# A change to a kernel

A Trainium2 kernel in raw Bass. Each change is traced through the code before it is run; then its result is given, and at the end why.

## The inputs

From the reference program:

~~~python
kernel_name = 'mk_gps_d1_gnn_r32_48c606'
~~~

The reference program's inputs, by name, type and shape:

~~~text
x: float32 [3125, 256]
src: int32 [50000]
dst: int32 [50000]
L0_gnn_W: float32 [256, 256]
L0_gnn_b: float32 [256]
L0_gnn_a_src: float32 [1, 8, 32]
L0_gnn_a_trg: float32 [1, 8, 32]
L0_mix_w_qkv: float32 [768, 256, 5]
L0_mix_bn_gamma: float32 [768]
L0_mix_bn_beta: float32 [768]
L0_mix_w_dw: float32 [768, 1, 5]
L0_mix_w_pw: float32 [768, 32, 1]
L0_mix_w_res: float32 [256, 512, 1]
L0_mix_b_res: float32 [256]
L0_ffn_Wr: float32 [256, 8]
L0_ffn_br: float32 [8]
L0_ffn_W1: float32 [8, 256, 256]
L0_ffn_b1: float32 [8, 256]
L0_ffn_g1: float32 [8, 256]
L0_ffn_be1: float32 [8, 256]
L0_ffn_m1: float32 [8, 256]
L0_ffn_v1: float32 [8, 256]
L0_ffn_W2: float32 [8, 256, 256]
L0_ffn_b2: float32 [8, 256]
L0_ffn_g2: float32 [8, 256]
L0_ffn_be2: float32 [8, 256]
L0_ffn_m2: float32 [8, 256]
L0_ffn_v2: float32 [8, 256]
L0_ffn_Wo: float32 [8, 256, 256]
L0_ffn_bo: float32 [8, 256]
~~~

## The kernel

This version passes the check below. Parts that the changes do not touch are left out, as marked.

~~~python
import math
from contextlib import ExitStack
import numpy as np
import concourse.bass as bass
from concourse import mybir
F32 = mybir.dt.float32
F32R = mybir.dt.float32r
BF16 = mybir.dt.bfloat16
I32 = mybir.dt.int32
I16 = mybir.dt.int16
ALU = mybir.AluOpType
ACT = mybir.ActivationFunctionType
AX = mybir.AxisListType
P = 128
N = 3125
E = 50000
F = 256
KC = F // P
H = 8
DH = F // H
NT = -(-N // P)
LASTN = N - (NT - 1) * P
NPAD = NT * P
HW = F + 2 * H
ROW = F + H
XP = F + 2
C2 = 768
MC = C2 // P
OC = 512
NX = 8
LN_EPS, BN_EPS, FBN_EPS, ATT_EPS, GAT_EPS = 1e-5, 1e-5, 1e-3, 1e-15, 1e-10
MIN_NORM = 1e-15
MAXNORM = float(np.float32(1.0 - 1e-5))
ATANH_MAX = math.atanh(MAXNORM)
SLOPE = 0.2
EC = 12
EG = EC * P
NG = -(-E // EG)
LASTE = E - (NG - 1) * EG
REST, PART = divmod(LASTE, P)
CHUNKS = [EC] * (NG - 1) + [-(-LASTE // P)]
TSHIFT = P.bit_length() - 1
PAD_DST = -1000000
SLOTS = 5
ROUNDS = 3 * -(-NT // 2)
EXPS = ROW
ROWC = 384
XT = 8
MIX0 = 2
LEAD = 2
PARTS = 3
XS = 12
BLOCKS = 7
BLOCK_TILES = [NT // BLOCKS + (i < NT % BLOCKS) for i in range(BLOCKS)]
FIRST_TILE = [sum(BLOCK_TILES[:b]) for b in range(BLOCKS)]
STEPS = [(e, i) for i in range(BLOCKS) for e in range(2)] + [(e, i) for e in range(2, NX) for i in range(BLOCKS)]
RAMP = 2 * BLOCKS
FIRST_STEP = {e: STEPS.index((e, 0)) for e in range(NX)}
LAST_STEP = {e: STEPS.index((e, BLOCKS - 1)) for e in range(NX)}
SPLIT = {FIRST_STEP[e] - 2 + m: (e, m) for e in range(2, NX) for m in range(3)}
HALVES = [[(t, min(2, FIRST_TILE[b] + BLOCK_TILES[b] - t)) for t in range(FIRST_TILE[b], FIRST_TILE[b] + BLOCK_TILES[b], 2)]
          for b in range(BLOCKS)]
NA = 16
PAIRS = [(t, min(2, NT - t)) for t in range(0, NT, 2)]
MAXB = 512
def columns(b):
    left = N - FIRST_TILE[b] * P
    return min(BLOCK_TILES[b] * P, left + left % 2)
def cut(start, size):
    return slice(start, start + size) if isinstance(start, int) else bass.ds(start, size)
def need(eng, sem, count):
    if count > 0:
        eng.wait_ge(sem, count)
class Chain:
    def __init__(self, eng, sem):
        self.eng, self.sem, self.n = eng, sem, 0
    def link(self, ins):
        ins.then_inc(self.sem, 1)
        self.n += 1
        self.eng.wait_ge(self.sem, self.n)
def program(nc, a, out):
    with ExitStack() as ctx:
        def sb(name, shape, dt=F32):
            return ctx.enter_context(nc.sbuf_tensor(name, shape, dt))
        def sem(name):
            return ctx.enter_context(nc.semaphore(name))
        table = nc.dram_tensor("projected_rows", [NPAD, ROW], F32, kind="Internal").ap()
        ranges = nc.dram_tensor("group_ranges", [2 * NG], I32, kind="Internal").ap()
        firsts = nc.dram_tensor("group_firsts", [2 * NG], I32, kind="Internal").ap()
        dst16 = nc.dram_tensor("targets16", [NG * EG], I16, kind="Internal").ap()
        bank = [ctx.enter_context(nc.psum_tensor(f"bank{i}", [P, 512], F32)) for i in range(8)]
        b_q, b_k, b_v, b_o, b_z, b_hte = bank[:6]
        b_seg = bank[6:8]
        with ExitStack() as late:
            def late_sb(name, columns_, dt=F32R):
                return late.enter_context(nc.sbuf_tensor(name, [P, columns_], dt))
# ... lines 97 to 104 left out
        FRH, FRL = (b[:, :].rearrange("p (k n) -> p k n", k=KC) for b in (frh_all, frl_all))
# ... lines 106 to 110 left out
        with ExitStack() as early_stack:
            def early_sb(name, columns_, dt=F32):
                return early_stack.enter_context(nc.sbuf_tensor(name, [P, columns_], dt))
# ... lines 114 to 118 left out
        FM = sb("feat_rows", [P, KC, NPAD])
        mixed = FM[:, :, :].rearrange("p c (t n) -> p t c n", n=P)
        ACC = sb("sums", [P, NT + 1, ROW])
        G = [sb(f"G{i}", [P, EC, ROW]) for i in range(SLOTS)]
        tt_odd = sb("TT_odd", [P, EC * ROW])
        oh = [sb(f"oh{i}", [P, EC, P]) for i in range(2)]
        ohT = [sb(f"ohT{i}", [P, EG], BF16) for i in range(2)]
        dstb = [sb(f"dstb{i}", [P, EG], I16) for i in range(2)]
        U = sb("U", [P, 2, 3, OC])
# ... lines 128 to 131 left out
        TT = [b[:, 0:2 * MC * P].rearrange("p (c n) -> p c n", c=MC) for b in (tt_all, tt_odd)]
# ... lines 133 to 148 left out
        key = sb("key", [P, NG, EC])
        rng_i = sb("rng_i", [NG, 6], I32)
        tab = sb("tab", [1, NG, 2], I32)
# ... lines 152 to 211 left out
        S = ohf[1][:, 0:2 * XP].rearrange("p (k n) -> p k n", k=KC)
        kbuf = [U[:, i, 0, :] for i in range(2)]
        vbuf = [U[:, i, 1, :] for i in range(2)]
        qbuf = [U[:, i, 2, :] for i in range(2)]
# ... lines 216 to 244 left out
        def exps(par, chunks=EC):
            return b_seg[par][:, EXPS:EXPS + chunks * H].rearrange("p (c h) -> p c h", c=chunks)
        def rounds_of(t):
            if t == -1:
                return (0,), (1, 2)
            first_ = 3 * (t // 2 + 1)
            both = ((first_,), (first_ + 1,)) if t % 2 == 0 else ((first_ + 2,), ())
            return tuple(tuple(r for r in slot if r < ROUNDS) for slot in both)
        def round_of(r):
            pair, part = divmod(r, 3)
            start = 2 * pair * P
            return pair, range(2 * part, 2 * part + 2), start, min(2 * P, NPAD - start)
        def tiles_of(b):
            return range(FIRST_TILE[b], FIRST_TILE[b] + BLOCK_TILES[b])
        def outputs_of(b):
            for j in range(-(-columns(b) // P)):
                size = min(P, columns(b) - j * P)
                yield j, slice(j * P, j * P + size), bank[4 + j // 2][0:size, (j % 2) * F:(j % 2 + 1) * F]
        block = ctx.enter_context(nc.Block())
        @block.sync
        def _(sp):
# ... lines 266 to 302 left out
            sp.wait_ge(s["rng_out"], 48)
            sp.dma_start(tab[:, :, :], ranges.rearrange("(a g c) -> a g c", a=1, c=2)).then_inc(s["rng_in"], 16)
            sp.dma_start(first_i, firsts[None, 0:NG].broadcast_to([P, NG])).then_inc(s["rng_in"], 16)
            sp.dma_start(firstm_i, firsts[None, NG:2 * NG].broadcast_to([P, NG])).then_inc(s["rng_in"], 16)
            def targets(g):
                edges = CHUNKS[g] * P
                need(sp, s["dstb_free"], g - 1)
                sp.dma_start(dstb[g % 2][:, 0:edges], dst16[g * EG:g * EG + edges][None, :].broadcast_to([P, edges])).then_inc(dstl[g % 2], 16)
# ... lines 311 to 316 left out
            def weights(e):
                for m, w in enumerate(("W1", "W2", "Wo")):
                    src = a[w][e:e + 1].rearrange("e (k p) f -> p (e k) f", p=P)
                    sp.dma_start(raw[e % 2][:, m], src).then_inc(w_raw[e % 2], 16)
# ... lines 321 to 353 left out
        def _(pool):
            g = nc.gpsimd
            chain = Chain(pool, s["gchain"])
            g.memset(x_in[:, NT - 1, 0:F], 0.0).then_inc(s["x_pad"], 1)
            g.memset(src_l[:, NG - 1, :], 0).then_inc(s["edge_fill"], 1)
# ... lines 359 to 361 left out
            g.memset(ip[:, 1:MC + 1, :], 0.0).then_inc(s["consts"], 1)
            chain.link(g.memset(ident[:, :], 0.0))
            g.iota(row_i, pattern=[[1, P]], base=0, channel_multiplier=0).then_inc(s["consts"], 1)
            g.iota(col_i[:, :], pattern=[[0, 1]], base=0, channel_multiplier=1).then_inc(s["consts"], 1)
# ... lines 366 to 369 left out
            def gather(grp):
# ... lines 371 to 376 left out
                need(pool, s["seg_ready"], grp - LEAD)
                for c in range(CHUNKS[grp]):
                    if c == 5:
                        need(pool, s["hte_ready"], grp - LEAD + 2)
# ... lines 381 to 393 left out
        def _(act):
            A = nc.scalar
            chain = Chain(act, s["achain"])
            act.wait_ge(s["rsq_in"], 1)
            A.activation(nd["t0"], nd["t1"], ACT.Sqrt).then_inc(s["rsq_out"], 1)
            act.wait_ge(s["rsq_in"], 2)
            A.activation(nd["n"], nd["n2"], ACT.Sqrt).then_inc(s["rsq_out"], 1)
            act.wait_ge(s["rsq_in"], 3)
            A.activation(nd["t1"], nd["t0"], ACT.Ln).then_inc(s["rsq_out"], 1)
            act.preload_act_table_set("natural_log_exp_and_others")
            act.wait_ge(s["wa_mm"], 1)
# ... lines 405 to 409 left out
            act.wait_ge(s["exs_in"], 1)
            A.activation(b_z[:, 0:NT * H].rearrange("p (t h) -> p t h", h=H), exr[:, :, :], ACT.Exp, bias=negc[:, 0:1]).then_inc(s["exs_out"], 1)
            act.wait_ge(s["cov_mm"], 1)
            for m in range(KC):
                A.copy(S[:, m, 0:F + 1], bank[m][:, 0:F + 1]).then_inc(s["s_copied"], 1)
            def exponentials(g):
                ch, par = CHUNKS[g], g % 2
                act.wait_ge(s["zl_ready"], g + 1)
                A.activation(G[g % SLOTS][:, 0:ch, F:ROW], zed[par][:, 0:ch, :], ACT.Exp, bias=negc[:, 0:1])
                if g >= 2:
                    act.wait_ge(s["acc_done"], g - 1)
                    act.wait_ge(s["g_free"], g - 1)
                A.activation(exps(par, ch), zed[par][:, 0:ch, :], ACT.Exp, bias=negc[:, 0:1]).then_inc(s["exp_done"], 1)
            def out_features(t):
                act.wait_ge(s["o_tr"], t + 1)
                A.copy(oT[:, :], b_o[:, :]).then_inc(s["oT_ready"], 1)
                A.activation(vbuf[t % 2], qbuf[t % 2], ACT.Square, accum_out=nd["no2"][:, t:t + 1]).then_inc(s["no2_ready"], 1)
            def squares(t):
                for m in range(3):
                    act.wait_ge(s["u_mm"], 3 * t + m + 1)
                    if m == 1:
                        A.activation(kbuf[t % 2], b_k[:, :], ACT.Relu)
                    need(act, s["u_evac"], 3 * t + m - 1)
                    A.activation(spill[(3 * t + m) % 2], bank[m][:, :], ACT.Square, accum_out=sq3[t % 2][:, m:m + 1]).then_inc(s["u_evac"], 1)
            def epsilon(t):
                e = epsr[t % 2]
                act.wait_ge(s["fsq_ready"], t + 1)
                need(act, s["no2_ready"], t - 1)
                chain.link(A.activation(e[:, 0:1], nd["fsq"][:, t:t + 1], ACT.Ln))
                chain.link(A.activation(e[:, 1:2], e[:, 0:1], ACT.Exp, scale=0.5, bias=lneps[:, 0:1]))
                A.activation(vbuf[t % 2], b_v[:, :], ACT.Identity, bias=e[:, 1:2]).then_inc(s["eps_ready"], 1)
            def batch_norm(r):
                pair, chunks, _, cols = round_of(r)
                act.wait_ge(s["z_mm"], r + 1)
                for i, c in enumerate(chunks):
                    ins = A.activation(TT[pair % 2][:, c, 0:cols], b_z[:, i * 256:i * 256 + cols], ACT.Relu,
                                       bias=baff[:, 1, c:c + 1], scale=baff[:, 0, c:c + 1])
                ins.then_inc(s["z_evac"], 1)
            def mixed_out(t):
                act.wait_ge(s["r_mm"], t + 1)
                A.copy(mixed[:, t], b_o[:, 0:F].rearrange("p (c n) -> p c n", c=KC)).then_inc(s["mixed_ready"], 1)
            def norms(t):
                act.wait_ge(s["ft_ready"], t + 1)
                need(act, s["nf2_ready"], t)
                A.activation(nspill[:, 0:F].rearrange("p (c n) -> p c n", c=KC), mixed[:, t], ACT.Square,
                             accum_out=nd["nf2"][:, t:t + 1]).then_inc(s["nf2_ready"], 1)
            def split_weights(e, m):
                ends = ("h1_mm", KC), ("h2_mm", KC), ("y_mm", 1)
                act.wait_ge(w_raw[e % 2], 48 * (e // 2 + 1))
                if e < 2:
                    act.wait_ge(s["g_free"], NG - 3)
                else:
                    act.wait_ge(s[ends[m][0]], ends[m][1] * (LAST_STEP[e - 2] + 1))
                A.copy(ew[:, e % 2, 0, m], raw[e % 2][:, m]).then_inc(s["w_hi"], 1)
            def scale_in(tiles):
                chain.link(A.activation(nd["t1"][:, tiles], nd["t0"][:, tiles], ACT.Ln))
                A.activation(nd["rs"][:, tiles], nd["t1"][:, tiles], ACT.Exp, scale=-0.5).then_inc(s["rsq_out"], 1)
            exponentials(0)
            act.wait_ge(s["rsq_in"], 4)
            chain.link(A.activation(tiny[:, 12:18], tiny[:, 6:12], ACT.Ln))
            A.activation(tiny[:, 18:24], tiny[:, 12:18], ACT.Exp, scale=-0.5).then_inc(s["rsq_out"], 1)
            act.wait_ge(s["baff_ready"], 1)
            for g in range(NG):
# ... lines 473 to 496 left out
                if g == NT + MIX0 + 1:
                    act.wait_ge(s["faff_in"], 1)
                    chain.link(A.activation(ftmp[:, :, :], fvec[:, 4:10:5, :], ACT.Ln))
                    A.activation(faff[:, 0:4:2, :], ftmp[:, :, :], ACT.Exp, scale=-0.5).then_inc(s["faff_out"], 1)
                    A.copy(wrh[:, :, :], wr[:, :, :]).then_inc(s["wr_hi"], 1)
                    for tt in range(NA, NT):
                        norms(tt)
                    act.wait_ge(s["th_in"], 1)
                    chain.link(A.activation(nd["t1"], nd["t0"], ACT.Ln))
                    A.activation(nd["ff"], nd["t1"], ACT.Exp, scale=-0.5).then_inc(s["rsq_out"], 1)
                if g == NT + MIX0 + 2:
                    act.wait_ge(s["th_in"], 2)
# ... lines 509 to 514 left out
            def rstd(b):
                act.wait_ge(s["rstd_in"], b + 1)
                cols = slice(FIRST_TILE[b], FIRST_TILE[b] + BLOCK_TILES[b])
                chain.link(A.activation(nd["t2"][:, cols], nd["t1"][:, cols], ACT.Ln))
                A.activation(nd["rstd"][:, cols], nd["t2"][:, cols], ACT.Exp, scale=-0.5).then_inc(s["rstd_out"], 1)
            def norm2(b):
                act.wait_ge(s["xs2_in"], b + 1)
                for t in tiles_of(b):
                    A.activation(ACC[:, t, 0:F].rearrange("p (c n) -> p c n", c=KC), mixed[:, t], ACT.Identity,
                                 bias=nd["nb"][:, t:t + 1], scale=nd["rstd"][:, t:t + 1]).then_inc(s["xs2_ready"], 1)
            def features2(t, n, half):
                act.wait_ge(s["tr2_done"], t + n)
                A.copy(FRH[:, :, t * P:(t + n) * P].rearrange("p k (t n) -> p k t n", n=P),
                       bank[6 + half][:, 0:n * F].rearrange("p (t k n) -> p k t n", k=KC, n=P)).then_inc(s["frh_ready"], n)
            def softmax(b):
                act.wait_ge(s["sm_in"], b + 1)
                tiles = slice(FIRST_TILE[b], FIRST_TILE[b] + BLOCK_TILES[b])
                A.activation(gate[:, tiles, :], gate[:, tiles, :], ACT.Exp).then_inc(s["sm_out"], 1)
            def hidden(n, layer):
                (e, b), par = STEPS[n], n % 2
                cols = columns(b)
                mm, done, hi, lo = (s[f"h{layer + 1}_{x}"] for x in ("mm", "r", "hi", "lo"))
                for m in range(KC):
# ... lines 538 to 540 left out
                    j = e * KC + m
                    A.activation(hid[layer][:, m, 0:cols], bank[2 * layer + m][:, 0:cols], ACT.Relu, bias=faff[:, 2 * layer + 1, j:j + 1],
                                 scale=faff[:, 2 * layer, j:j + 1]).then_inc(done, 1)
                if layer == 0:
                    need(act, s["h2_mm"], (n - 1) * KC)
# ... lines 546 to 549 left out
            def features_of(b):
                for half, (t, n) in enumerate(HALVES[b]):
                    features2(t, n, half)
# ... lines 553 to 580 left out
        def _(pe):
            T = nc.tensor
# ... lines 583 to 590 left out
            def turn(t):
                pe.wait_ge(s["xs_ready"], t + 1)
                need(pe, s["fs_ready"], t - 1)
                for c in range(KC):
                    ins = T.transpose(bank[t % 2][:, c * P:(c + 1) * P], x_in[:, t, c * P:(c + 1) * P], ident[:, :])
                ins.then_inc(s["tr_done"], 1)
            def project(t):
                pe.wait_ge(s["fs_ready"], t + 1)
                need(pe, s["hp_ready"], t - 3)
                for c in range(KC):
                    ins = T.matmul(bank[2 + t % 4][:, 0:HW], FM[:, c, t * P:(t + 1) * P], wx[:, c, :], start=(c == 0), stop=(c == KC - 1))
                ins.then_inc(s["proj_mm"], 1)
# ... lines 603 to 627 left out
            def spread():
                pe.wait_ge(s["s_copied"], 2)
                for m in range(KC):
                    for o, w in ((bank[2 + m][:, 0:512], slice(0, 512)), (bank[m][:, 0:256], slice(512, C2))):
                        for k in range(KC):
                            ins = T.matmul(o, S[:, k, m * P:(m + 1) * P], wqkv[:, k, w], start=(k == 0), stop=(k == KC - 1))
                ins.then_inc(s["sw_mm"], 1)
            def variances():
                pe.wait_ge(s["prod_ready"], 1)
                for c in range(MC):
                    for m in range(KC):
                        T.matmul(b_z[:, c:c + 1], prod[:, m, c * P:(c + 1) * P], ones[:, 0:1], start=(m == 0), stop=(m == KC - 1))
                    for m in range(KC):
                        ins = T.matmul(b_z[:, 8 + 2 * c:10 + 2 * c], wqkv[:, m, c * P:(c + 1) * P], dk[:, m, :], start=(m == 0), stop=(m == KC - 1))
                ins.then_inc(s["var_mm"], 1)
# ... lines 643 to 646 left out
            def per_edge(g):
                par, w = g % 2, PARTS * H
                for c in range(CHUNKS[g]):
                    ins = T.matmul(b_hte[:, c * w:(c + 1) * w], ohT[par][:, c * P:(c + 1) * P], hsel[par][:, :], start=True, stop=True)
                return ins
            def targets(g):
                pe.wait_ge(s["win_ready"], g + 1)
                need(pe, s["zl_ready"], g)
                per_edge(g).then_inc(s["hte_ready"], 1)
            def sums_of(g):
                ch = CHUNKS[g]
                for c in range(ch):
                    ins = T.matmul(b_seg[g % 2][:, 0:ROW], oh[g % 2][:, c, :], G[g % SLOTS][:, c, :], start=(c == 0), stop=(c == ch - 1))
                return ins
            later = {}
            def more_targets(g):
                more = later[g] = pe.value_load(tab[0:1, g:g + 1, 1], min_val=0, max_val=NPAD // P)
                with pe.If(more > 0):
                    with pe.Fori(0, more) as w:
                        done = pe.snap(turns_a)
                        pe.wait_ge(s["xoT"], done + 1)
                        per_edge(g).then_inc(s["xhte"], 1)
                        pe.reg_add(turns_a, turns_a, 1)
            def more_sums(g):
                more = later.pop(g)
                with pe.If(more > 0):
                    with pe.Fori(0, more) as w:
                        done = pe.snap(turns_b)
                        pe.wait_ge(s["xoh"], done + 1)
                        sums_of(g).then_inc(s["xseg"], 1)
                        pe.reg_add(turns_b, turns_b, 1)
            def sums(g):
                pe.wait_ge(s["msg_ready"], g + 1)
                need(pe, s["acc_done"], g - 1)
                sums_of(g).then_inc(s["seg_ready"], 1)
            def channels(r):
                _, chunks, start, cols = round_of(r)
                if r == 0:
                    pe.wait_ge(s["baff_ready"], 1)
                need(pe, s["z_evac"], r)
                for i, c in enumerate(chunks):
                    for k in range(KC):
                        ins = T.matmul(b_z[:, i * 256:i * 256 + cols], wqkv[:, k, c * P:(c + 1) * P], FM[:, k, start:start + cols],
                                       start=(k == 0), stop=(k == KC - 1))
                ins.then_inc(s["z_mm"], 1)
            def u_rows(t):
                pe.wait_ge(s["z_evac"], 3 * (t // 2 + 1))
                need(pe, s["o_ready"], t)
                need(pe, s["u_evac"], 3 * t)
                for m in range(3):
                    for h in range(2):
                        c = 2 * m + h
                        ins = T.matmul(bank[m][:, h * 256:(h + 1) * 256], TT[t // 2 % 2][:, c, t % 2 * P:(t % 2 + 1) * P], ip[:, 0:c + 2:c + 1, :], start=True, stop=True)
                    ins.then_inc(s["u_mm"], 1)
            def out_features(t):
                pe.wait_ge(s["o_ready"], t + 1)
                need(pe, s["mixed_ready"], t)
                for c in range(4):
                    ins = T.transpose(b_o[:, c * P:(c + 1) * P], qbuf[t % 2][:, c * P:(c + 1) * P], ident[:, :])
                ins.then_inc(s["o_tr"], 1)
            def mixed_out(t):
                pe.wait_ge(s["oT_ready"], t + 1)
                for c in range(4):
                    half, src = divmod(c, 2)
                    ins = T.matmul(b_o[:, 0:F], oT[:, c * P:(c + 1) * P], wres[:, 2 * src + half, :], start=(c == 0), stop=(c == 3))
                ins.then_inc(s["r_mm"], 1)
# ... lines 713 to 743 left out
            def turn2(t, n, half, b):
                pe.wait_ge(s["xs2_ready"], t + n)
                need(pe, s["frl_ready"], FIRST_TILE[b])
                if half == 1:
                    need(pe, s["sm_in"], b)
                for j in range(n):
                    for c in range(KC):
                        ins = T.transpose(bank[6 + half][:, j * F + c * P:j * F + (c + 1) * P], ACC[:, t + j, c * P:(c + 1) * P], ident[:, :])
                ins.then_inc(s["tr2_done"], n)
            def scores(b):
                pe.wait_ge(s["frl_ready"], FIRST_TILE[b] + BLOCK_TILES[b])
                if b == 0:
                    pe.wait_ge(s["wr_lo"], 1)
                for j, t in enumerate(tiles_of(b)):
                    rows = slice(t * P, (t + 1) * P)
                    o = bank[7][:, j * NX:(j + 1) * NX]
                    for k in range(KC):
                        T.matmul(o, FRH[:, k, rows], wrh[:, k, :], start=(k == 0), stop=False)
                        T.matmul(o, FRH[:, k, rows], wrl[:, k, :], start=False, stop=False)
                        ins = T.matmul(o, FRL[:, k, rows], wrh[:, k, :], start=False, stop=(k == KC - 1))
                ins.then_inc(s["lg_mm"], 1)
            def split_product(out_, lh, ll, rh, rl, k):
                T.matmul(out_, lh, rh, start=(k == 0), stop=False)
                T.matmul(out_, lh, rl, start=False, stop=False)
                return T.matmul(out_, ll, rh, start=False, stop=(k == KC - 1))
            def weights(e, m):
                pe.wait_ge(s["w_hi"], 3 * e + m + 1)
                pe.wait_ge(s["w_lo"], 3 * e + m + 1)
# ... lines 772 to 800 left out
            def third(n):
                (e, b), par = STEPS[n], n % 2
                if b == 0:
                    weights(e, 2)
                pe.wait_ge(s["h2_hi"], n + 1)
                pe.wait_ge(s["h2_lo"], n + 1)
                need(pe, s["y_add"], n)
                for j, nodes_, y in outputs_of(b):
                    for k in range(KC):
                        ins = split_product(y, hidh[1][par][:, k, nodes_], hidl[1][par][:, k, nodes_], ew[:, e % 2, 0, 2, k, :], ew[:, e % 2, 1, 2, k, :], k)
                ins.then_inc(s["y_mm"], 1)
# ... lines 812 to 829 left out
            def turns_of(b):
                for half, (t, n) in enumerate(HALVES[b]):
                    turn2(t, n, half, b)
# ... lines 833 to 851 left out
        def _(dve):
            V = nc.vector
            link = Chain(dve, s["vchain"]).link
            def newton(y, v, tmp):
                link(V.tensor_tensor(tmp, y, y, ALU.mult))
                link(V.tensor_tensor(tmp, tmp, v, ALU.mult))
                link(V.tensor_scalar(tmp, tmp, -0.5, 1.5, ALU.mult, ALU.add))
                link(V.tensor_tensor(y, y, tmp, ALU.mult))
            def mean_and_variance():
                mean, var, d = mv[:, :, 0], mv[:, :, 1], nd["t2"]
                V.tensor_tensor(d, stats[:, :, 1], stats[:, :, 4], ALU.subtract)
                V.tensor_tensor(mean, stats[:, :, 1], stats[:, :, 4], ALU.add)
                link(V.tensor_tensor(var, stats[:, :, 2], stats[:, :, 5], ALU.add))
                V.tensor_tensor(d, d, d, ALU.mult)
                V.tensor_scalar(mean, mean, 0.5, None, ALU.mult)
                link(V.tensor_scalar(var, var, 1.0 / F, None, ALU.mult))
                link(V.scalar_tensor_tensor(out=var, in0=d, scalar=0.25, in1=var, op0=ALU.mult, op1=ALU.add))
            def row_stats(t):
                return V.bn_stats(stats[:, t, :], x_in[:, t, 0:F])
# ... lines 871 to 879 left out
            dve.wait_ge(s["rsq_out"], 1)
            link(V.reciprocal(nd["rstd"], nd["t0"]))
            newton(nd["rstd"], nd["t1"], nd["t0"])
            link(V.tensor_tensor(nd["t0"], nd["rstd"], nd["rstd"], ALU.mult))
# ... lines 884 to 889 left out
            link(V.tensor_scalar(nd["t0"], nd["t0"], 1.0, None, ALU.add))
            link(V.reciprocal(nd["scale"], nd["t1"]))
            V.tensor_tensor(nd["t0"], nd["t0"], nd["scale"], ALU.mult).then_inc(s["rsq_in"], 1)
            dve.wait_ge(s["rsq_out"], 3)
            link(V.reciprocal(nd["scale"], nd["n"]))
            link(V.tensor_scalar(nd["t1"], nd["t1"], 0.5, None, ALU.mult))
            link(V.tensor_tensor(nd["f0"], nd["t1"], nd["scale"], ALU.mult))
            link(V.tensor_scalar(nd["t2"], nd["n2"], 0.01, None, ALU.min))
            link(V.tensor_scalar(nd["t1"], nd["t2"], 1.0 / 9, 1.0 / 7, ALU.mult, ALU.add))
# ... lines 899 to 904 left out
            link(V.tensor_tensor(nd["f0"], nd["f0"], nd["t1"], ALU.add))
            link(V.reciprocal(nd["inv_f0"], nd["f0"]))
            link(V.tensor_tensor(nd["scale"], nd["rstd"], nd["f0"], ALU.mult))
            def norm1(t):
                V.tensor_scalar(x_in[:, t, 0:F], x_in[:, t, 0:F], mv[:, t, 0:1], nd["scale"][:, t:t + 1], ALU.subtract, ALU.mult).then_inc(s["xs_ready"], 1)
            norm1(0)
            norm1(1)
# ... lines 912 to 931 left out
            def project(t):
                dve.wait_ge(s["proj_mm"], t + 1)
                V.scalar_tensor_tensor(out=hst[:, t, :], in0=bank[2 + t % 4][:, F:HW], scalar=nd["inv_f0"][:, t:t + 1],
                                       in1=hbias[:, F:HW], op0=ALU.mult, op1=ALU.add)
                V.scalar_tensor_tensor(out=ACC[:, t, :], in0=bank[2 + t % 4][:, 0:ROW], scalar=nd["inv_f0"][:, t:t + 1],
                                       in1=hbias[:, 0:ROW], op0=ALU.mult, op1=ALU.add).then_inc(s["hp_ready"], 1)
# ... lines 938 to 973 left out
            link(V.tensor_tensor(target[:, :], first_f[:, :], firstm[:, :], ALU.subtract))
            link(V.tensor_scalar(target[:, :], target[:, :], col_f[:, 0:1], None, ALU.add))
            link(V.scalar_tensor_tensor(out=target[:, :], in0=below[:, :], scalar=float(P), in1=target[:, :], op0=ALU.mult, op1=ALU.add))
            hht = hst[:, :, H:2 * H]
            link(V.tensor_copy(hst3[:, :, 0, :], hht))
            link(V.tensor_tensor(hrem[:, :, :], hht, hst3[:, :, 0, :], ALU.subtract))
            link(V.tensor_copy(hst3[:, :, 1, :], hrem[:, :, :]))
            link(V.tensor_tensor(hrem[:, :, :], hrem[:, :, :], hst3[:, :, 1, :], ALU.subtract))
            link(V.tensor_copy(hst3[:, :, 2, :], hrem[:, :, :]))
            turns_a = dve.alloc_register("dve_extra_a")
            turns_b = dve.alloc_register("dve_extra_b")
            dve.reg_mov(turns_a, 0)
            dve.reg_mov(turns_b, 0)
            tile_of, more_of = {}, {}
            def load_window(g):
                _, values = nc.values_load_multi_w_load_instructions(tab[0:1, g, :], engines=[mybir.EngineType.DVE], min_val=0, max_val=NT - 1)
                tile_of[g], more_of[g] = values
            def drained(ins):
                dve.drain()
            def halves(tile):
                return [hst3[:, bass.ds(tile + i, 1), :, :].rearrange("p a j h -> p (a j h)") for i in range(2)]
            def window(g):
                par = g % 2
                load_window(g)
                lower, upper = halves(tile_of[g])
                need(dve, s["win_ready"], g)
                V.tensor_scalar(htmp[:, :], upper, below[:, g:g + 1], None, ALU.mult).then_inc(s["win_tmp"], 1)
                dve.wait_ge(dstl[par], 16 * (g // 2 + 1))
                edges = CHUNKS[g] * P
                V.tensor_scalar(ohT[par][:, 0:edges], dstb[par][:, 0:edges], target[:, g:g + 1], None, ALU.is_equal)
                dve.wait_ge(s["win_tmp"], g + 1)
                V.scalar_tensor_tensor(out=hsel[par][:, :], in0=lower, scalar=above[:, g:g + 1], in1=htmp[:, :],
                                       op0=ALU.mult, op1=ALU.add).then_inc(s["win_ready"], 1)
            def parts_of(ch):
                return b_hte[:, 0:ch * PARTS * H].rearrange("p (c j h) -> p c h j", c=ch, j=PARTS)
            def scores(g):
                ch, par = CHUNKS[g], g % 2
                z = zed[par][:, 0:ch, :]
                dve.wait_ge(gath[g % SLOTS], sum(16 * CHUNKS[i] for i in range(g % SLOTS, g + 1, SLOTS)))
                dve.wait_ge(s["hte_ready"], g + 1)
                V.tensor_reduce(z, parts_of(ch), AX.X, ALU.add).then_inc(s["z_part"], 1)
                dve.wait_ge(s["z_part"], g + 1)
                V.tensor_tensor(z, z, G[g % SLOTS][:, 0:ch, F:ROW], ALU.add).then_inc(s["z_done"], 1)
                more = more_of[g]
                with dve.If(more > 0):
                    V.memset(dcur[:, 0:1], 0.0)
                    with dve.Fori(1, more + 1) as w:
                        done = dve.snap(turns_a)
                        tile = nc.s_assert_within(dve.snap(tile_of[g] + w), 0, NT - 1,
                                                  skip_runtime_bounds_check_because="a group's last window starts at or before its last target")
                        lower, upper = halves(tile)
                        dve.drain()
                        V.tensor_scalar(dcur[:, 0:1], dcur[:, 0:1], float(P), None, ALU.add)
                        dve.drain()
                        V.tensor_tensor(dcur[:, 1:2], target[:, g:g + 1], dcur[:, 0:1], ALU.add)
                        V.tensor_scalar(htmp[:, :], upper, below[:, g:g + 1], None, ALU.mult)
                        dve.drain()
                        V.tensor_scalar(ohT[par][:, 0:ch * P], dstb[par][:, 0:ch * P], dcur[:, 1:2], None, ALU.is_equal)
                        V.scalar_tensor_tensor(out=hsel[par][:, :], in0=lower, scalar=above[:, g:g + 1], in1=htmp[:, :],
                                               op0=ALU.mult, op1=ALU.add).then_inc(s["xoT"], 1)
                        dve.wait_ge(s["xhte"], done + 1)
                        V.tensor_reduce(zmore[:, 0:ch, :], parts_of(ch), AX.X, ALU.add)
                        dve.drain()
                        V.tensor_tensor(z, z, zmore[:, 0:ch, :], ALU.add)
                        dve.drain()
                        dve.reg_add(turns_a, turns_a, 1)
                dve.wait_ge(s["z_done"], g + 1)
                V.scalar_tensor_tensor(out=z, in0=z, scalar=SLOPE, in1=z, op0=ALU.mult, op1=ALU.max).then_inc(s["zl_ready"], 1)
                V.sem_inc(s["dstb_free"], 1)
            def onehot(out_, keys, par, ch):
                return V.tensor_tensor(out_, keys[:, :, None].broadcast_to([P, ch, P]),
                                       b_seg[par][:, ROWC:ROWC + P][:, None, :].broadcast_to([P, ch, P]), ALU.is_equal)
            def messages(g):
                ch, par = CHUNKS[g], g % 2
                dve.wait_ge(s["exp_done"], g + 1)
                onehot(oh[par][:, 0:ch, :], key[:, g, 0:ch], par, ch)
                parts = [(P, slice(0, EC))] if ch == EC else [(P, slice(0, REST)), (PART, slice(REST, REST + 1))]
                for rows, cs in parts:
                    V.tensor_tensor(mxe[0:rows, cs, :], mxe[0:rows, cs, :], exps(par)[0:rows, cs, :], ALU.max)
                m3 = G[g % SLOTS][:, 0:ch, 0:F].rearrange("p c (h d) -> p c h d", h=H)
                V.tensor_tensor(m3, m3, exps(par, ch)[:, :, :, None].broadcast_to([P, ch, H, DH]), ALU.mult).then_inc(s["msg_ready"], 1)
            def accumulate(g, tile):
                for part, mask in ((tile, above), (tile + 1, below)):
                    rows = ACC[:, bass.ds(part, 1), :].rearrange("p a f -> p (a f)")
                    ins = V.scalar_tensor_tensor(out=rows, in0=b_seg[g % 2][:, 0:ROW], scalar=mask[:, g:g + 1], in1=rows, op0=ALU.mult, op1=ALU.add)
                return ins
            def window_key(out_, offset, column_, order):
                order(V.scalar_tensor_tensor(out=out_, in0=offset, scalar=0.0, in1=column_, op0=ALU.is_ge, op1=ALU.mult))
                order(V.scalar_tensor_tensor(out=out_, in0=offset, scalar=float(P), in1=out_, op0=ALU.is_lt, op1=ALU.mult))
                order(V.tensor_scalar(out_, out_, -1.0, None, ALU.add))
            def collect(g):
                ch, par = CHUNKS[g], g % 2
                tile, more = tile_of.pop(g), more_of.pop(g)
                need(dve, s["acc_done"], g)
                dve.wait_ge(s["seg_ready"], g + 1)
                accumulate(g, tile).then_inc(s["acc_done"], 1)
                with dve.If(more > 0):
                    V.memset(dcur[:, 0:1], 0.0)
                    with dve.Fori(1, more + 1) as w:
                        done = dve.snap(turns_b)
                        later = nc.s_assert_within(dve.snap(tile + w), 0, NT - 1,
                                                   skip_runtime_bounds_check_because="a group's last window starts at or before its last target")
                        dve.drain()
                        V.tensor_scalar(dcur[:, 0:1], dcur[:, 0:1], float(P), None, ALU.add)
# ... lines 1078 to 1080 left out
                        window_key(xkey[:, :], xtmp[:, :], mod_f[:, g, :], drained)
                        onehot(oh[par][:, 0:ch, :], xkey[:, 0:ch], par, ch).then_inc(s["xoh"], 1)
                        dve.wait_ge(s["xseg"], done + 1)
                        accumulate(g, later)
# ... lines 1085 to 1089 left out
            link(V.tensor_scalar(mod_f[:, :, :], mod_f[:, :, :], 1.0, None, ALU.add))
            window_key(key[:, :, :], dst_f[:, :, :], mod_f[:, :, :], link)
            link(V.memset(mxe[:, :, :], 0.0))
            window(1)
# ... lines 1094 to 1103 left out
            V.memset(ACC[:, NT, :], 0.0).then_inc(s["acc_init"], 1)
            dve.wait_ge(s["acc_init"], 1)
            link(V.tensor_reduce(tiny[0:LASTN, 2:3], exs[0:LASTN, NT - 1, :], AX.X, ALU.max))
            dve.wait_ge(s["w_mix"], 80)
            dve.wait_ge(s["sw_mm"], 1)
            V.tensor_scalar(dk[:, :, 0], S[:, :, F], 1.0 / N, None, ALU.mult)
            for m in range(KC):
                V.tensor_tensor(prod[:, m, 0:512], wqkv[:, m, 0:512], bank[2 + m][:, 0:512], ALU.mult)
                ins = V.tensor_tensor(prod[:, m, 512:C2], wqkv[:, m, 512:C2], bank[m][:, 0:C2 - 512], ALU.mult)
            ins.then_inc(s["prod_ready"], 1)
            for q in range(P // 32):
                rows = slice(q * 32, (q + 1) * 32)
                V.tensor_tensor(ip[rows, 1:MC + 1, q * 32:(q + 1) * 32], wpw[rows],
                                mixvec[rows, 2, :][:, :, None].broadcast_to([32, MC, 32]), ALU.mult)
            V.memset(lneps[:, :], math.log(ATT_EPS / ATANH_MAX))
            messages(0)
            dve.wait_ge(s["var_mm"], 1)
            dz = b_z[:, 8:8 + 2 * MC:2]
            kz = b_z[:, 9:9 + 2 * MC:2]
            link(V.tensor_copy(baff[:, 0, :], dz))
            link(V.tensor_tensor(baff[:, 1, :], baff[:, 0, :], kz, ALU.add))
            link(V.tensor_tensor(baff[:, 0, :], baff[:, 0, :], baff[:, 0, :], ALU.mult))
            link(V.scalar_tensor_tensor(out=tiny[:, 6:12], in0=b_z[:, 0:MC], scalar=1.0 / N, in1=baff[:, 0, :], op0=ALU.mult, op1=ALU.subtract))
            link(V.tensor_scalar(tiny[:, 6:12], tiny[:, 6:12], 0.0, BN_EPS, ALU.max, ALU.add))
            V.tensor_copy(baff[:, 0, :], tiny[:, 6:12]).then_inc(s["rsq_in"], 1)
            dve.wait_ge(s["rsq_out"], 4)
            newton(tiny[:, 18:24], tiny[:, 6:12], tiny[:, 12:18])
            link(V.tensor_tensor(baff[:, 0, :], tiny[:, 18:24], mixvec[:, 0, :], ALU.mult))
            link(V.tensor_tensor(tiny[:, 12:18], baff[:, 0, :], baff[:, 1, :], ALU.mult))
            V.tensor_tensor(baff[:, 1, :], mixvec[:, 1, :], tiny[:, 12:18], ALU.subtract).then_inc(s["baff_ready"], 1)
            scores(1)
            window(2)
            A2 = ATANH_MAX ** 2
            def mix(t):
                par = t % 2
                dve.wait_ge(s["u_evac"], 3 * t + 3)
                link(V.tensor_reduce(tiny[:, 0:1], sq3[par][:, :], AX.X, ALU.add))
                V.tensor_scalar(nd["fsq"][:, t:t + 1], tiny[:, 0:1], A2, None, ALU.max).then_inc(s["fsq_ready"], 1)
                link(V.tensor_reduce(ksum[:, :], kbuf[par].rearrange("p (g d) -> p g d", d=32), AX.X, ALU.add))
                V.scalar_tensor_tensor(out=qbuf[par].rearrange("p (g d) -> p g d", d=32), in0=b_q[:, :].rearrange("p (g d) -> p g d", d=32),
                                       scalar=0.0, in1=ksum[:, :, None].broadcast_to([P, 16, 32]), op0=ALU.max, op1=ALU.mult).then_inc(s["qk_ready"], 1)
                dve.wait_ge(s["eps_ready"], t + 1)
                link(V.reciprocal(vbuf[par], vbuf[par]))
                link(V.tensor_tensor(b_v[:, :], vbuf[par], b_v[:, :], ALU.mult))
                V.tensor_tensor(qbuf[par], qbuf[par], b_v[:, :], ALU.mult).then_inc(s["o_ready"], 1)
            def with_bias(t):
                V.scalar_tensor_tensor(out=mixed[:, t], in0=mixed[:, t], scalar=nd["rs"][:, t:t + 1], in1=bres[:, :].rearrange("p (c n) -> p c n", c=KC),
                                       op0=ALU.mult, op1=ALU.add).then_inc(s["ft_ready"], 1)
            def with_rows(t):
                dve.wait_ge(x_back[t % XS], 16 * (t // XS + 1))
                V.scalar_tensor_tensor(out=mixed[:, t], in0=mixed[:, t], scalar=nd["ff"][:, t:t + 1],
                                       in1=xst[:, t % XS, :].rearrange("p (c n) -> p c n", c=KC), op0=ALU.mult, op1=ALU.add).then_inc(s["m_ready"], 1)
            def scale_in(tiles):
                dve.wait_ge(s["no2_ready"], tiles.stop)
                V.tensor_scalar(nd["t0"][:, tiles], nd["no2"][:, tiles], MIN_NORM ** 2, None, ALU.max).then_inc(s["rsq_in"], 1)
            def scale_out(tiles):
                rs, fsq = nd["rs"][:, tiles], nd["fsq"][:, tiles]
                newton(rs, nd["t0"][:, tiles], nd["t1"][:, tiles])
                link(V.reciprocal(fsq, fsq))
                link(V.tensor_scalar(fsq, fsq, A2, None, ALU.mult))
                link(V.tensor_scalar(rs, rs, ATANH_MAX, None, ALU.mult))
                link(V.tensor_tensor(rs, rs, fsq, ALU.min))
                dve.wait_ge(s["mixed_ready"], tiles.stop)
            for g in range(1, NG):
# ... lines 1168 to 1170 left out
                if g == NT + MIX0 + 2:
                    dve.wait_ge(s["nf2_ready"], NT)
                    V.tensor_scalar(nd["t0"], nd["nf2"], MIN_NORM ** 2, None, ALU.max).then_inc(s["th_in"], 1)
                messages(g)
                collect(g - 1)
                if g == NT + MIX0 + 3:
                    for tt in range(6, 12):
                        with_rows(tt)
                if g == NT + MIX0 + 4:
                    for tt in range(18, NT):
                        with_rows(tt)
                if g + 1 < NG:
                    scores(g + 1)
                if g + 2 < NG:
                    window(g + 2)
                if 0 <= t < NT:
                    mix(t)
                if g == NA + MIX0 + 1:
                    scale_in(slice(0, NA))
                if g == NA + MIX0 + 2:
                    dve.wait_ge(s["rsq_out"], 5)
                    scale_out(slice(0, NA))
                if NA + MIX0 + 2 <= g < NA + MIX0 + 2 + NA // 2:
                    for i in range(2):
                        with_bias(2 * (g - NA - MIX0 - 2) + i)
                if g == NT + MIX0 + 1:
                    dve.wait_ge(s["w_ffn"], 48)
                    v_ = fvec[:, 4:10:5, :]
                    link(V.tensor_scalar(v_, v_, FBN_EPS, None, ALU.add))
                    V.sem_inc(s["faff_in"], 1)
                    dve.wait_ge(s["rsq_out"], 6)
                    scale_out(slice(NA, NT))
                    for tt in range(NA, NT):
# ... lines 1204 to 1225 left out
            def split_weights(e, m):
                dve.wait_ge(s["w_hi"], 3 * e + m + 1)
                V.tensor_tensor(ew[:, e % 2, 1, m], raw[e % 2][:, m], ew[:, e % 2, 0, m].bitcast(F32), ALU.subtract).then_inc(s["w_lo"], 1)
# ... lines 1229 to 1240 left out
            def weights_of(tiles):
                link(V.tensor_scalar(winv[:, tiles, :], ACC[:, tiles, F:ROW], guard[:, 0:1], None, ALU.add))
                V.reciprocal(winv[:, tiles, :], winv[:, tiles, :]).then_inc(s["winv_ready"], 1)
            weights_of(slice(0, BLOCK_TILES[0]))
            def node_rows(b):
                first_, n = FIRST_TILE[b], BLOCK_TILES[b]
                ts = slice(first_, first_ + n)
                dve.wait_ge(s["winv_ready"], min(b, 1) + 1)
                y = ACC[:, ts, 0:F].rearrange("p t (h d) -> p t h d", h=H)
                link(V.tensor_tensor(y, y, winv[:, ts, :][:, :, :, None].broadcast_to([P, n, H, DH]), ALU.mult))
                m = mixed[:, ts]
                link(V.tensor_tensor(m, m, ACC[:, ts, 0:F].rearrange("p t (c n) -> p t c n", c=KC), ALU.add))
            def statistics(b):
                ts = tiles_of(b)
                cols = slice(ts[0], ts[-1] + 1)
                for t in ts:
                    ins = V.bn_stats(stats[:, t, :], mixed[:, t])
                link(ins)
                for t in ts:
                    ins = V.bn_aggr(mv[:, t, :], stats[:, t, :])
                link(ins)
                V.tensor_scalar(nd["t1"][:, cols], mv[:, cols, 1], LN_EPS, None, ALU.add).then_inc(s["rstd_in"], 1)
            def rstd(b):
                cols = slice(FIRST_TILE[b], FIRST_TILE[b] + BLOCK_TILES[b])
                dve.wait_ge(s["rstd_out"], b + 1)
                newton(nd["rstd"][:, cols], nd["t1"][:, cols], nd["t2"][:, cols])
                V.scalar_tensor_tensor(out=nd["nb"][:, cols], in0=mv[:, cols, 0], scalar=-1.0, in1=nd["rstd"][:, cols],
                                       op0=ALU.mult, op1=ALU.mult).then_inc(s["xs2_in"], 1)
            def rest_rows(t, n, half):
                dve.wait_ge(s["frh_ready"], t + n)
                rows = slice(t * P, (t + n) * P)
                V.tensor_tensor(FRL[:, :, rows].rearrange("p k (t n) -> p k t n", n=P), bank[6 + half][:, 0:n * F].rearrange("p (t k n) -> p k t n", k=KC, n=P),
                                FRH[:, :, rows].bitcast(F32).rearrange("p k (t n) -> p k t n", n=P), ALU.subtract).then_inc(s["frl_ready"], n)
            def softmax_in(b):
                n = BLOCK_TILES[b]
                g_ = gate[:, FIRST_TILE[b]:FIRST_TILE[b] + n, :]
                dve.wait_ge(s["lg_mm"], b + 1)
                link(V.tensor_tensor(g_, bank[7][:, 0:n * NX].rearrange("p (t e) -> p t e", e=NX), brb[:, None, :].broadcast_to([P, n, NX]), ALU.add))
                link(V.tensor_reduce(gred[:, 0:n], g_, AX.X, ALU.max))
                V.tensor_tensor(g_, g_, gred[:, 0:n, None].broadcast_to([P, n, NX]), ALU.subtract).then_inc(s["sm_in"], 1)
            def softmax_out(b):
                n = BLOCK_TILES[b]
                g_ = gate[:, FIRST_TILE[b]:FIRST_TILE[b] + n, :]
                dve.wait_ge(s["sm_out"], b + 1)
                link(V.tensor_reduce(gred[:, 0:n], g_, AX.X, ALU.add))
                link(V.reciprocal(gred[:, 0:n], gred[:, 0:n]))
                link(V.tensor_tensor(g_, g_, gred[:, 0:n, None].broadcast_to([P, n, NX]), ALU.mult))
                V.sem_inc(s["gates"], 1)
            def rest_of(n, layer):
                cols, par = columns(STEPS[n][1]), n % 2
                dve.wait_ge(s[f"h{layer + 1}_hi"], n + 1)
                V.tensor_tensor(hidl[layer][par][:, :, 0:cols], hid[layer][:, :, 0:cols], hidh[layer][par][:, :, 0:cols].bitcast(F32),
                                ALU.subtract).then_inc(s[f"h{layer + 1}_lo"], 1)
            def add_outputs(n):
                e, b = STEPS[n]
                dve.wait_ge(s["y_mm"], n + 1)
                need(dve, s["y_add"], n)
                for j, nodes_, y in outputs_of(b):
                    t = FIRST_TILE[b] + j
                    rows = nodes_.stop - nodes_.start
                    m = mixed[0:rows, t]
                    ins = V.scalar_tensor_tensor(out=m, in0=y.rearrange("p (c n) -> p c n", c=KC), scalar=gate[0:rows, t, e:e + 1], in1=m,
                                                 op0=ALU.mult, op1=ALU.add)
                ins.then_inc(s["y_add"], 1)
            def add_shares(i):
                for n in range(2 * i - 2, min(2 * i, len(PAIRS))):
                    t, tiles = PAIRS[n]
                    dve.wait_ge(s["bo_mm"], n + 1)
                    dve.wait_ge(s["y_add"], RAMP + i)
                    m = mixed[:, t:t + tiles]
                    V.tensor_tensor(m, m, bank[6 + n % 2][:, 0:tiles * F].rearrange("p (t c n) -> p t c n", t=tiles, c=KC), ALU.add).then_inc(s["x2b"], 1)
                    dve.wait_ge(s["x2b"], n + 1)
            def rest_rows_of(b):
                for half, (t, n) in enumerate(HALVES[b]):
                    rest_rows(t, n, half)
# ... lines 1316 to 1354 left out
    def g(name):
        return np.asarray(i[name])
    def cols(v):
        return v.reshape(NX, KC, P).transpose(2, 0, 1).reshape(P, NX * KC)
    def chunked(v):
        return v.reshape((2, 4, 3, 32) + v.shape[1:]).swapaxes(1, 2).swapaxes(0, 1)
    def per_partition(v):
        return chunked(v).reshape(MC, P).T
# ... lines 1363 to 1381 left out
def kernel(**inputs):
    import concourse.bacc as bacc
    from concourse.bass_utils import run_bass_kernel_spmd
    nc = bacc.Bacc("TRN2", target_bir_lowering=False, num_devices=1)
    arrays = _layout(inputs)
    args = {k: nc.dram_tensor(f"in_{k}", v.shape, mybir.dt.from_np(v.dtype), kind="ExternalInput").ap() for k, v in arrays.items()}
    out = nc.dram_tensor("out", (N, F), F32, kind="ExternalOutput").ap()
    program(nc, args, out)
    r = run_bass_kernel_spmd(nc, [{f"in_{k}": v for k, v in arrays.items()}], core_ids=[0])
    return r.results[0]["out"]
~~~

## The check

Each version is built for the chip and then run in the instruction-level simulator with its race detector on. The run must end, and the outputs must be finite and agree with the reference within bounds. A version can fail by a data race, a semaphore race, a deadlock, NaN or inf, wrong values, a read of memory that it has not written, or a refusal by the build. The simulator fills memory that was never written with NaN and refuses most reads of bytes that still belong to an earlier tile.

## Change 1, to the kernel above

~~~diff
--- before.py
+++ after.py
@@ -437,7 +437,11 @@
                 need(act, s["no2_ready"], t - 1)
                 chain.link(A.activation(e[:, 0:1], nd["fsq"][:, t:t + 1], ACT.Ln))
                 chain.link(A.activation(e[:, 1:2], e[:, 0:1], ACT.Exp, scale=0.5, bias=lneps[:, 0:1]))
-                A.activation(vbuf[t % 2], b_v[:, :], ACT.Identity, bias=e[:, 1:2]).then_inc(s["eps_ready"], 1)
+                chain.link(A.activation(vbuf[t % 2], b_v[:, :], ACT.Abs, bias=e[:, 1:2]))
+                chain.link(A.activation(b_k[:, :], vbuf[t % 2], ACT.Ln))
+                A.activation(b_k[:, :], b_k[:, :], ACT.Exp, scale=-1.0)
+                act.wait_ge(s["qk_ready"], t + 1)
+                A.activation(kbuf[t % 2], b_v[:, :], ACT.Sign, bias=e[:, 1:2]).then_inc(s["eps_ready"], 1)
             def batch_norm(r):
                 pair, chunks, _, cols = round_of(r)
                 act.wait_ge(s["z_mm"], r + 1)
@@ -986,7 +990,8 @@
             dve.reg_mov(turns_b, 0)
             tile_of, more_of = {}, {}
             def load_window(g):
-                _, values = nc.values_load_multi_w_load_instructions(tab[0:1, g, :], engines=[mybir.EngineType.DVE], min_val=0, max_val=NT - 1)
+                _, values = nc.values_load_multi_w_load_instructions(tab[0:1, g, :], engines=[mybir.EngineType.DVE], min_val=0, max_val=NT - 1,
+                                                                          skip_runtime_bounds_check_because="targets are node numbers")
                 tile_of[g], more_of[g] = values
             def drained(ins):
                 dve.drain()
@@ -1043,10 +1048,12 @@
             def onehot(out_, keys, par, ch):
                 return V.tensor_tensor(out_, keys[:, :, None].broadcast_to([P, ch, P]),
                                        b_seg[par][:, ROWC:ROWC + P][:, None, :].broadcast_to([P, ch, P]), ALU.is_equal)
-            def messages(g):
+            def targets_of(g):
                 ch, par = CHUNKS[g], g % 2
                 dve.wait_ge(s["exp_done"], g + 1)
                 onehot(oh[par][:, 0:ch, :], key[:, g, 0:ch], par, ch)
+            def messages(g):
+                ch, par = CHUNKS[g], g % 2
                 parts = [(P, slice(0, EC))] if ch == EC else [(P, slice(0, REST)), (PART, slice(REST, REST + 1))]
                 for rows, cs in parts:
                     V.tensor_tensor(mxe[0:rows, cs, :], mxe[0:rows, cs, :], exps(par)[0:rows, cs, :], ALU.max)
@@ -1116,6 +1123,7 @@
                 V.tensor_tensor(ip[rows, 1:MC + 1, q * 32:(q + 1) * 32], wpw[rows],
                                 mixvec[rows, 2, :][:, :, None].broadcast_to([32, MC, 32]), ALU.mult)
             V.memset(lneps[:, :], math.log(ATT_EPS / ATANH_MAX))
+            targets_of(0)
             messages(0)
             dve.wait_ge(s["var_mm"], 1)
             dz = b_z[:, 8:8 + 2 * MC:2]
@@ -1133,6 +1141,7 @@
             V.tensor_tensor(baff[:, 1, :], mixvec[:, 1, :], tiny[:, 12:18], ALU.subtract).then_inc(s["baff_ready"], 1)
             scores(1)
             window(2)
+            targets_of(1)
             A2 = ATANH_MAX ** 2
             def mix(t):
                 par = t % 2
@@ -1142,10 +1151,15 @@
                 link(V.tensor_reduce(ksum[:, :], kbuf[par].rearrange("p (g d) -> p g d", d=32), AX.X, ALU.add))
                 V.scalar_tensor_tensor(out=qbuf[par].rearrange("p (g d) -> p g d", d=32), in0=b_q[:, :].rearrange("p (g d) -> p g d", d=32),
                                        scalar=0.0, in1=ksum[:, :, None].broadcast_to([P, 16, 32]), op0=ALU.max, op1=ALU.mult).then_inc(s["qk_ready"], 1)
+            def ratio(t):
+                par = t % 2
+                y = b_k[:, :]
                 dve.wait_ge(s["eps_ready"], t + 1)
-                link(V.reciprocal(vbuf[par], vbuf[par]))
+                link(V.tensor_tensor(b_v[:, :], b_v[:, :], kbuf[par], ALU.mult))
+                link(V.tensor_tensor(vbuf[par], vbuf[par], y, ALU.mult))
+                link(V.scalar_tensor_tensor(out=vbuf[par], in0=vbuf[par], scalar=-2.0, in1=y, op0=ALU.add, op1=ALU.mult))
                 link(V.tensor_tensor(b_v[:, :], vbuf[par], b_v[:, :], ALU.mult))
-                V.tensor_tensor(qbuf[par], qbuf[par], b_v[:, :], ALU.mult).then_inc(s["o_ready"], 1)
+                V.scalar_tensor_tensor(out=qbuf[par], in0=b_v[:, :], scalar=-1.0, in1=qbuf[par], op0=ALU.mult, op1=ALU.mult).then_inc(s["o_ready"], 1)
             def with_bias(t):
                 V.scalar_tensor_tensor(out=mixed[:, t], in0=mixed[:, t], scalar=nd["rs"][:, t:t + 1], in1=bres[:, :].rearrange("p (c n) -> p c n", c=KC),
                                        op0=ALU.mult, op1=ALU.add).then_inc(s["ft_ready"], 1)
@@ -1185,6 +1199,10 @@
                     window(g + 2)
                 if 0 <= t < NT:
                     mix(t)
+                if g + 1 < NG:
+                    targets_of(g + 1)
+                if 0 <= t < NT:
+                    ratio(t)
                 if g == NA + MIX0 + 1:
                     scale_in(slice(0, NA))
                 if g == NA + MIX0 + 2:
~~~

### Trace

1. The hunks in order.
 - ACT `epsilon(t)`: `ACT.Identity` on `b_v` becomes `Abs` into `vbuf[t % 2]`, `Ln` into `b_k` (bank 1), `Exp` in place in `b_k`, a wait on `qk_ready`, and `Sign` into `kbuf[t % 2]`, which carries `eps_ready`.
 - DVE `load_window`: a keyword that skips the runtime bounds check on `tab` values.
 - DVE `messages(g)` splits: the `exp_done` wait and `onehot` into `oh[g % 2]` go to `targets_of(g)`.
 - `targets_of(0)` is called before `messages(0)`, and `targets_of(1)` after `window(2)`.
 - `mix(t)` ends at `qk_ready`; the new `ratio(t)` uses `b_v`, `b_k`, `vbuf`, `kbuf`, `qbuf` and signals `o_ready`.
 - In the loop, `targets_of(g + 1)` then `ratio(t)` follow `mix(t)`.

2. Is the arithmetic right? Let x = v + e. ACT gives vbuf = |x|, y = exp(-ln|x|), kbuf = sign(x). DVE forms v·sign(x), then |x|·y, then (|x|y − 2)·y, which is −y(2 − |x|y), one Newton step with the sign reversed. The product with `b_v` and then `scalar=-1.0` restores the sign, so qbuf becomes q·v/x, as before. An error r in y becomes about r², so a 400-ULP seed is harmless.

3. Can it overflow? `fsq` is at least A2, so e is at least 1e-15 (`lneps` is log(ATT_EPS / ATANH_MAX)). `TT` comes out of `Relu`, so v = 0 is common on the identity half: x is about 1e-15, y about 1e15, and (1 − 2)·1e15·0 = 0, finite. Only v exactly −e would give Ln(0), and the old reciprocal gave inf there as well. Padding rows have the same clamp.

4. Who else touches bank 1 while ACT uses it as scratch? The earlier readers are the `Relu` on `b_k` and the `Square` on `bank[m]`, both on ACT. `epsilon(t)` waits for `fsq_ready`, which DVE raises after `u_evac >= 3 * t + 3`; those reads are over. The next PE writer is `u_rows(t+1)`, with `need(pe, s["o_ready"], t)` at argument t+1, so o_ready ≥ t+1. That increment is on the last line of `ratio(t)`, after its two reads of `y`. For t = 0, 12 and 24 the counts are 1, 13 and 25. No bank-1 overlap remains.

5. Are the ACT operations ordered among themselves? `Abs` and `Ln` are linked through `achain`, so `Ln` reads finished vbuf and `Exp` reads finished `b_k`. `Exp` carries no increment; `Sign` follows and signals. The Trainium skill gives ScalarE's queue as strict FIFO, and the same reliance is visible in `exponentials`, whose first `Exp` into `G` has no increment and is published by the second's `exp_done`. `Sign` does not touch `b_k`.

6. Could `Sign` overwrite kbuf before DVE's sum reads it? `tensor_reduce(ksum, kbuf)` is linked before the op carrying `qk_ready`, and ACT waits for `qk_ready >= t + 1` first. `ratio(t)` then reads kbuf after `eps_ready`. The next writer, the `Relu` of `squares(t+2)`, waits on `u_mm` of t+2, which waits on o_ready ≥ t+2. That closes kbuf. `b_v` is written by DVE only after `eps_ready`, when both ACT reads of it are done.

7. Are the operands legal? Each DVE op in `ratio` has at most one PSUM tensor input: `b_v` with kbuf, vbuf with `y`, vbuf with `y`, vbuf with `b_v`, `b_v` with qbuf. The Trainium skill's limit of one PSUM input is respected. All are fp32 on 128 partitions from partition 0. ACT may read and write PSUM fp32. The skill names abs and sign among the cheap functions; a table switch would only cost time.

8. Is `oh` overwritten too early? `targets_of(g+1)` in trip g writes `oh[(g+1) % 2]`, last read by `sums_of(g-1)`. In the same trip `collect(g - 1)` waits for `seg_ready >= g`, and any extra windows wait on `xseg`. Trip 1: `targets_of(2)` writes oh[0] after `collect(0)`. Trip 15: `targets_of(16)` follows `collect(14)`. Trip 32: g + 1 = 33 = NG, skipped, and `sums(32)` uses the one-hot from trip 31 with 7 chunks. Each group gets exactly one.

9. `S` is a view of oh[1]. Does `targets_of(1)` destroy it early? PE's read ended by `sw_mm >= 1`; DVE's `dk` read stands ahead of the product that carries `prod_ready`, PE waits for `prod_ready` before it raises `var_mm`, and DVE has waited for `var_mm`, which covers that read. Other views of oh, if any, are left out; the move passes only lines 1168 to 1170.

10. Does `messages(g)` lose its protection? Its `exp_done` wait has already been executed in `targets_of(g)` on the same engine. `exps(par)` is next rewritten by `exponentials(g+2)`, which waits for acc_done ≥ g+1, raised by `collect(g)` after `messages(g)`. The ROWC columns, 384 to 511, lie outside 0:264 and 264:360.

11. Can the earlier `exp_done` wait deadlock? In trip g, `targets_of(g+1)` needs exp_done ≥ g+2, from `exponentials(g+1)`: zl_ready ≥ g+2 comes from `scores(g + 1)` earlier in the trip, and acc_done ≥ g from `collect(g - 1)`. The g_free producer is left out, but the same threshold concerns group g−1, already collected. For targets_of(1) only zl_ready ≥ 2 applies.

12. The remaining question is the place of `exponentials(g+1)` on ACT relative to `out_features(t)`, which needs `o_ready` from `ratio(t)` now behind that wait, and relative to the blocks at g = 28, which need `faff_in`. The ACT loop's lines 473 to 496 are left out. `exponentials(0)` before the loop indicates a g+1 call inside it; if that comes ahead of these blocks there is no cycle. `epsilon(t)` itself depends only on `mix(t)`, which precedes `targets_of(g+1)`, so either order with it is free.

13. The bounds keyword only drops a runtime check. Window values were within 0..NT−1 in the passing run and are unchanged.

14. Weighing: bank 1 as scratch is the riskiest new access, and `need(pe, s["o_ready"], t)` closes it. Math, operands and one-hot reuse close as well. What stays open is a deadlock through the unseen ACT order, with no printed line showing a cycle. The forecast is a pass.

Verdict before the run: it passes the check (chance of passing: 77 in 100).

### Result

The version passed the check. It also gave the right result on a Trainium2 chip.

## Why change 1 passed

A near version failed with a data race:

~~~text
PsumBankConflict: PSUM bank conflict (core 0): DVE READ(bank6) and the earlier Activation WRITE(bank6) both use PSUM bank 6, partitions 0-31, and nothing orders them: the earlier instruction is Activation instruction #35 and engine DVE is only synchronized with Activation instructions through #33.
Prior Instruction I-1713 : ACT Activation out=[dt.float32@bank6_set+264:[[512, 128], [1, 96]]] in=[dt.float32@zed0_set:[[96, 128], [1, 96]], dt.float32@negc_set:[[1, 128], [1, 1]], 1, 0] func=ActivationFunctionType.Exp  update:S[exp_done]++1
[cut]
~~~

From that version to this one:

~~~diff
--- before.py
+++ after.py
@@ -991,5 +991,6 @@
             tile_of, more_of = {}, {}
             def load_window(g):
-                _, values = nc.values_load_multi_w_load_instructions(tab[0:1, g, :], engines=[mybir.EngineType.DVE], min_val=0, max_val=NT - 1)
+                _, values = nc.values_load_multi_w_load_instructions(tab[0:1, g, :], engines=[mybir.EngineType.DVE], min_val=0, max_val=NT - 1,
+                                                                          skip_runtime_bounds_check_because="targets are node numbers")
                 tile_of[g], more_of[g] = values
             def drained(ins):
@@ -1050,8 +1051,8 @@
             def targets_of(g):
                 ch, par = CHUNKS[g], g % 2
+                dve.wait_ge(s["exp_done"], g + 1)
                 onehot(oh[par][:, 0:ch, :], key[:, g, 0:ch], par, ch)
             def messages(g):
                 ch, par = CHUNKS[g], g % 2
-                dve.wait_ge(s["exp_done"], g + 1)
                 parts = [(P, slice(0, EC))] if ch == EC else [(P, slice(0, REST)), (PART, slice(REST, REST + 1))]
                 for rows, cs in parts:
~~~

The easiest place to break is the one-hot's read of the segment bank. `targets_of(g)` calls `onehot`, which reads columns 384 to 511 of `b_seg[g % 2]`. ACT's second `Exp` in `exponentials(g)` writes columns 264 to 359 of the same bank for a full group. Disjoint columns do not help. The Trainium skill states that two engines must not use one PSUM bank × quadrant at once, and the message applies that to bank 6, partitions 0-31.

The passing version keeps `dve.wait_ge(s["exp_done"], g + 1)` as the first wait of `targets_of`, ahead of the read. The near version had it in `messages`, behind the one-hot. Its message fits that unprotected pair: the printed part names a DVE read of bank 6, without the operation, and I-1713, the `Exp` that carries `exp_done`, with DVE synchronized only through Activation #33 and not #35. The operands `zed0` and [1, 96] fit a full even group, likely group 0, which the message does not number. In the kernel before the change the wait stood before `onehot` inside `messages`.

`messages(g)` needs no second wait, because `targets_of(g)` runs earlier on DVE. ACT's next rewrite of that bank waits for `acc_done` of g + 1, raised by `collect(g)`. The bank-1 scratch is held by `need(pe, s["o_ready"], t)`. The near version on a chip: not run.

The trace in hindsight. The forecast was right. Three steps hold a false clause, and none changes the outcome. Step 4 counts t = 24, but tiles run from 0 to 24, so there is no `u_rows(25)`; there it is PE's `out_features(24)` that waits for `o_ready` of 25. Step 7 puts sign among the cheap functions, but the list of those is relu, copy, identity and abs; sign is named only among the functions with a 1 ULP budget. Step 12 says that `epsilon(t)` depends only on `mix(t)`, but `need(act, s["no2_ready"], t - 1)` also ties it to `out_features(t-2)` and so to `ratio(t-2)`, which runs two trips earlier. Steps 10 and 11 decided it: they follow the moved `exp_done` wait and find its producers earlier in the trip. Step 10 closes the reuse of the bank for g + 2, but it sets the ROWC columns against 0:264 and 264:360, and that separation does not order ACT and DVE within one bank. No step says that the wait ahead of `onehot` is what keeps ACT and DVE apart there, and step 14 puts the main risk in bank 1. Step 12 rested on the left-out ACT loop, step 11 partly on the unprinted `g_free` producer, and step 9 on unprinted views of `oh`. The pass settles that no cycle arises, and the chip run settles the accuracy of the new quotient for these inputs.

To carry over. When a function that reads PSUM is split and its first half moved earlier, check that the wait on the other engine's write to that bank moves with the first read, even if the columns are disjoint.
